# Batch 1's transposes of the quantised activations moved from the tensor engine and PSUM to DMA transposes on the SP queue

A Trainium2 kernel in raw Bass, reviewed for correctness before it was run.

## The reference

~~~python
import numpy as np
import jax
import jax.numpy as jnp
def _softmax(x, axis=-1):
    return jax.nn.softmax(x, axis=axis)
def _gelu(x):
    return jax.nn.gelu(x, approximate=True)
def _silu(x):
    return jax.nn.silu(x)
def _sigmoid(x):
    return jax.nn.sigmoid(x)
def _layernorm(x, axis=-1, eps=1e-05):
    m = jnp.mean(x, axis=axis, keepdims=True)
    v = jnp.var(x, axis=axis, keepdims=True)
    return (x - m) / jnp.sqrt(v + eps)
def _scatter_add(tgt, idx, src, axis=0):
    return tgt.at[idx].add(src)
def _segment_sum(src, seg, n):
    return jax.ops.segment_sum(src, seg, n)
kernel_name = 'mk_flamingo_gated_d1_seqx_r4_0bcec6'
def setup_inputs(seed: int=0):
    np.random.seed(seed)
    _w = jnp.asarray
    def _rec_inputs():
        import jax
        import jax.numpy as jnp
        _rk = jax.random.key(seed)
        x = -0.000125 + 0.9999 * jax.random.normal(jax.random.fold_in(_rk, 1), (2, 512, 1024), jnp.float32)
        _lenS = 512 - jax.random.randint(jax.random.fold_in(_rk, 7), (2,), 0, max(1, 512 // 4) + 1, jnp.int32)
        _lenS2 = 1024 - jax.random.randint(jax.random.fold_in(_rk, 8), (2,), 0, max(1, 1024 // 4) + 1, jnp.int32)
        _ctx_4096P = jax.random.normal(jax.random.fold_in(_rk, 11), (2, 16, 1024), jnp.float32)
        _ctx_4096c = jax.random.dirichlet(jax.random.fold_in(_rk, 511), 0.3 * jnp.ones((16,), jnp.float32), (2, 1024))
        _ctx_4096t = jnp.einsum('bsk,bkd->bsd', _ctx_4096c, _ctx_4096P)
        _ctx_4096t = _ctx_4096t * jax.lax.rsqrt(jnp.mean(jnp.square(_ctx_4096t)) + 1e-12) * 0.953939
        ctx_4096 = -5.72187e-05 + 0.999849 * (_ctx_4096t + 0.3 * jax.random.normal(jax.random.fold_in(_rk, 611), (2, 1024, 1024), jnp.float32))
        _g = jax.random.normal(jax.random.fold_in(_rk, 9001), (2, 1), jnp.float32)
        _g = jnp.sign(_g) * jnp.maximum(jnp.abs(_g), 1.0) + (_g == 0) * 1.0
        g_xattn = _g[0]
        g_ffn = _g[1]
        return (x, ctx_4096, g_xattn, g_ffn)
    x, ctx_4096, g_xattn, g_ffn = _rec_inputs()
    def _L0_xattn_setup():
        import jax, jax.numpy as jnp
        import numpy as np
        QMIN = 0.0
        QMAX = 255.0
        def fake_quant(x, scale, zp):
            s = scale.reshape(())
            z = zp.reshape(())
            q = jnp.clip(jnp.round(x / s + z), QMIN, QMAX)
            return (q - z) * s
        key = jax.random.key(seed)
        k1, k2 = jax.random.split(key)
        B, M, K, N = (4, 512, 1024, 1024)
        x1 = jax.random.normal(k1, (B, M, K), dtype=jnp.float32)
        x2 = jax.random.normal(k2, (B, K, N), dtype=jnp.float32)
        x1_scale = jnp.full((1,), 8.0 / 255.0, dtype=jnp.float32)
        x1_zp = jnp.full((1,), 128.0, dtype=jnp.float32)
        x2_scale = jnp.full((1,), 8.0 / 255.0, dtype=jnp.float32)
        x2_zp = jnp.full((1,), 128.0, dtype=jnp.float32)
        return {'x1': x1, 'x2': x2, 'x1_scale': x1_scale, 'x1_zp': x1_zp, 'x2_scale': x2_scale, 'x2_zp': x2_zp}
    _L0_xattn_all = _L0_xattn_setup()
    _L0_xattn_in = {k: v for k, v in _L0_xattn_all.items() if k in ('x1_scale', 'x1_zp', 'x2_scale', 'x2_zp')}
    del _L0_xattn_all
    def _L0_ffn_setup():
        import jax, jax.numpy as jnp
        import numpy as np
        B, S, D, O, E, R = (4, 512, 1024, 1024, 8, 16)
        SCALING = 32.0 / 16.0
        MAX_THRESHOLD = 0.125
        key = jax.random.key(seed)
        ks = jax.random.split(key, 8)
        return {'x': jax.random.normal(ks[0], (B, S, D), jnp.float32), 'W_base': jax.random.normal(ks[1], (O, D), jnp.float32) * (1.0 / np.sqrt(D)), 'b_base': jax.random.normal(ks[2], (O,), jnp.float32) * 0.02, 'W_gate': jax.random.normal(ks[3], (E, D), jnp.float32) * (1.0 / np.sqrt(D)), 'W_thr': jax.random.normal(ks[4], (D,), jnp.float32) * (1.0 / np.sqrt(D)), 'b_thr': jax.random.normal(ks[5], (1,), jnp.float32) * 0.02, 'A_w': jax.random.normal(ks[6], (E, R, D), jnp.float32) * (1.0 / np.sqrt(D)), 'B_w': jax.random.normal(ks[7], (E, O, R), jnp.float32) * (1.0 / np.sqrt(R))}
    _L0_ffn_all = _L0_ffn_setup()
    _L0_ffn_in = {k: v for k, v in _L0_ffn_all.items() if k in ('W_base', 'b_base', 'W_gate', 'W_thr', 'b_thr', 'A_w', 'B_w')}
    del _L0_ffn_all
    return {'x': x, 'ctx_4096': ctx_4096, 'g_xattn': g_xattn, 'g_ffn': g_ffn, 'L0_xattn_x1_scale': _L0_xattn_in['x1_scale'], 'L0_xattn_x1_zp': _L0_xattn_in['x1_zp'], 'L0_xattn_x2_scale': _L0_xattn_in['x2_scale'], 'L0_xattn_x2_zp': _L0_xattn_in['x2_zp'], 'L0_ffn_W_base': _L0_ffn_in['W_base'], 'L0_ffn_b_base': _L0_ffn_in['b_base'], 'L0_ffn_W_gate': _L0_ffn_in['W_gate'], 'L0_ffn_W_thr': _L0_ffn_in['W_thr'], 'L0_ffn_b_thr': _L0_ffn_in['b_thr'], 'L0_ffn_A_w': _L0_ffn_in['A_w'], 'L0_ffn_B_w': _L0_ffn_in['B_w']}
def reference(x, ctx_4096, g_xattn, g_ffn, L0_xattn_x1_scale, L0_xattn_x1_zp, L0_xattn_x2_scale, L0_xattn_x2_zp, L0_ffn_W_base, L0_ffn_b_base, L0_ffn_W_gate, L0_ffn_W_thr, L0_ffn_b_thr, L0_ffn_A_w, L0_ffn_B_w):
    import jax
    import jax.numpy as jnp
    def _L0_xattn_ref(x1, x2, x1_scale, x1_zp, x2_scale, x2_zp):
        import jax, jax.numpy as jnp
        import numpy as np
        QMIN = 0.0
        QMAX = 255.0
        def fake_quant(x, scale, zp):
            s = scale.reshape(())
            z = zp.reshape(())
            q = jnp.clip(jnp.round(x / s + z), QMIN, QMAX)
            return (q - z) * s
        q1 = fake_quant(x1, x1_scale, x1_zp)
        q2 = fake_quant(x2, x2_scale, x2_zp)
        return jnp.matmul(q1, q2)
    def _L0_ffn_ref(x, W_base, b_base, W_gate, W_thr, b_thr, A_w, B_w):
        import jax, jax.numpy as jnp
        import numpy as np
        B, S, D, O, E, R = (4, 512, 1024, 1024, 8, 16)
        SCALING = 32.0 / 16.0
        MAX_THRESHOLD = 0.125
        base = jnp.einsum('bsd,od->bso', x, W_base) + b_base
        xf = x.reshape(-1, D)
        gate = jax.nn.softmax(xf @ W_gate.T, axis=-1)
        thr = jax.nn.sigmoid(xf @ W_thr + b_thr[0]) * MAX_THRESHOLD
        adapted = gate - thr[:, None]
        selected = (adapted >= 0).astype(x.dtype)
        w = adapted * selected
        wsum = jnp.sum(w, axis=-1, keepdims=True)
        wsum = jnp.where(wsum == 0, jnp.ones_like(wsum), wsum)
        w = w / wsum
        h = jnp.einsum('nd,erd->ner', xf, A_w)
        moe = jnp.einsum('ner,ne,eor->no', h, w, B_w) * SCALING
        return base + moe.reshape(base.shape)
    x = x + jnp.tanh(g_xattn[0]) * _L0_xattn_ref(_layernorm(x, axis=-1), ctx_4096, L0_xattn_x1_scale, L0_xattn_x1_zp, L0_xattn_x2_scale, L0_xattn_x2_zp)
    x = x + jnp.tanh(g_ffn[0]) * _L0_ffn_ref(_layernorm(x, axis=-1), L0_ffn_W_base, L0_ffn_b_base, L0_ffn_W_gate, L0_ffn_W_thr, L0_ffn_b_thr, L0_ffn_A_w, L0_ffn_B_w)
    return x
_drawn_inputs = setup_inputs
def setup_inputs(seed=0):
    import zlib
    import numpy as np
    out = dict(_drawn_inputs(seed))
    spreads = {}
    factors = {'L0_ffn_b_base': 62.626, 'L0_ffn_W_thr': 24.161}
    for name, (base, spread) in spreads.items():
        noise = np.random.default_rng([zlib.crc32(name.encode()), seed]).standard_normal(out[name].shape)
        drawn = base * np.exp(spread * noise) if base else spread * noise
        out[name] = jnp.asarray(drawn.astype(out[name].dtype))
    for name, factor in factors.items():
        out[name] = (out[name] * factor).astype(out[name].dtype)
    return out
~~~

## The kernel before

This version passed the check below.

Parts that the change does not touch are left out, as marked.

~~~python
from contextlib import ExitStack
import concourse.bass as bass
from concourse import mybir
F32 = mybir.dt.float32
F32R = mybir.dt.float32r
BF16 = mybir.dt.bfloat16
FP16 = mybir.dt.float16
U8 = mybir.dt.uint8
ALU = mybir.AluOpType
ACT = mybir.ActivationFunctionType
AX = mybir.AxisListType
P = 128
CENTRE = 128.0
EPS = 1e-5
SCALING = 2.0
MAX_THRESHOLD = 0.125
def gated_block(nc, x, ctx_in, g_x, g_f, x1_scale, x1_zp, x2_scale, x2_zp,
                W_base, b_base, W_gate, W_thr, b_thr, A_w, B_w, out):
    B, S, D = x.shape
    O = W_base.shape[0]
    E, R, _ = A_w.shape
    assert E * R == P and O == D
    KT = D // P
    MT = S // P
    T = B * MT
    H = 512
    NH = D // H
    KH = KT // NH
    CPH = KT // 2
    CPB = NH * CPH
    G = P + E + 1
    GP = G + G % 2
    WC = GP + O
    NP = 3
    step = -(-WC // (2 * NP)) * 2
    piece = [(i * step, min((i + 1) * step, WC)) for i in range(NP)]
    outp = [(max(GP - a, 0), max(a - GP, 0), b - max(a, GP)) for a, b in piece]
    NS = 6
    NW = 2
    NU = 3
    A1_AFTER = 3
    WH = O // P // NH
    OWN_W = 4
# ... lines 44 to 46 left out
    turn_of = {key: n // NS + 1 for n, key in enumerate(chunks)}
    early = [("A", 0, 0), ("A", 0, 1), ("gates", 0, 0)] + [("W", o, i) for o in range(2) for i in range(NH)]
    late = [("W", o, i) for o in range(2, O // P) for i in range(NH)] + [("B", 0, 0), ("B", 0, 1)]
    flips = [("q1", t) for t in range(MT)] + [("rows", 0), ("cols", 0, 0), ("cols", 0, 1)] + early
    flips += [("ln", 0, 0), ("ln", 0, 1)] + late[:3]
    for t in range(T):
        if t == A1_AFTER:
            flips += [("rows", 1), ("cols", 1, 0), ("cols", 1, 1)]
        if t == 0:
            flips += late[3:12]
        if t + 1 < T:
            flips += [("ln", t + 1, 0), ("ln", t + 1, 1)]
        flips += [("hw", t, 0)]
        if t == 0:
            flips += late[12:]
        if t + 2 == A1_AFTER:
            flips += [("q1", MT), ("q1", MT + 1)]
        if t + 1 == A1_AFTER:
            flips += [("q1", MT + 2), ("q1", MT + 3)]
    flip_no = {key: n for n, key in enumerate(flips)}
    flip_bank_of, before_in_bank, last_in_bank = {}, {}, {}
    n_alternate = 0
    for n, key in enumerate(flips):
        if key in early:
            i = (5, 0, 7, 6, 5, 0, 6)[early.index(key)]
        elif key in late:
            i = (5, 3, 7, 4, 5, 3, 4, 5, 3, 4, 5, 3, 4, 5)[late.index(key)]
        elif key[0] == "q1" and key[1] >= MT:
            i = (1, 2, 5, 4)[key[1] - MT]
        else:
            i = 6 + n_alternate % 2
            n_alternate += 1
        flip_bank_of[key] = i
        before_in_bank[key] = last_in_bank.get(i)
        last_in_bank[i] = key
    copies = [k for k in flips if k[0] == "q1"]
    col_sums = [k for k in flips if k[0] == "cols"]
    reads = [k for k in flips if k[0] not in ("q1", "cols")]
    split_keys = [k for k in reads if k[0] != "rows"]
    copy_no = {key: n for n, key in enumerate(copies)}
    read_no = {key: n for n, key in enumerate(reads)}
    split_no = {key: n for n, key in enumerate(split_keys)}
    col_adds = [(0, 0, 1), (0, 1, 1), (0, 0, 2), (0, 0, 3), (0, 1, 2), (0, 1, 3)]
    col_adds += [(1, 1, 0), (1, 1, 1), (1, 1, 2), (1, 0, 0), (1, 1, 3), (1, 0, 1), (1, 0, 2), (1, 0, 3)]
    own_col_adds = [(0, 0, 0), (0, 1, 0)]
    es = ExitStack()
    with es:
        def sb(name, shape, dt=F32):
            return es.enter_context(nc.sbuf_tensor(name, shape, dt))
        def sem(name):
            return es.enter_context(nc.semaphore(name))
# ... lines 98 to 102 left out
        q2u = sb("q2u", [P, NU, 2 * H], U8)
        q1 = sb("q1", [P, 2, D], BF16)
        q1T = sb("q1T", [P, KT, S], BF16)
        WTh = sb("WTh", [P, KT, WC], F32R)
        hw = sb("hw", [P, P])
# ... lines 108 to 114 left out
        ones_h = sb("ones_h", [P, P], FP16)
        colacc = sb("colacc", [P, NH, H], FP16)
        mhalf = sb("mhalf", [P, 1])
        prm = sb("prm", [P, 8])
# ... lines 119 to 124 left out
        with nc.sbuf_tensor("landing", [P, KT * WC + 2 * O + 4 * D], F32) as landing:
# ... lines 126 to 137 left out
        def home(key):
            return own_home[key] if key in own_home else ring[:, slot_of[key], :]
        bank = [es.enter_context(nc.psum_tensor(f"bank{i}", [P, H], F32)) for i in range(8)]
        S1, Z1, S2, Z2, GX, GF, BT_ = [prm[:, i:i + 1] for i in range(7)]
# ... lines 142 to 160 left out
        act_step = sem("act_step")
        s_tanh = sem("s_tanh")
        s_const = sem("s_const")
        bias_scaled = sem("bias_scaled")
        moments = [sem("ln1_moments"), sem("ln2_moments")]
        coefs = [sem("ln1_coefs"), sem("ln2_coefs")]
        q1_affine = sem("q1_affine")
        q1_ready = sem("q1_ready")
        ctx_affine = sem("ctx_affine")
        q2_ready = sem("q2_ready")
        flipped = sem("flipped")
        flip_hi = sem("flip_hi")
        col_added = sem("col_added")
        flip_read = sem("flip_read")
        q1T_copied = sem("q1T_copied")
        prod_ready = sem("prod_ready")
        x1_part = sem("x1_part")
        cols_scaled = sem("cols_scaled")
        cols_added = sem("cols_added")
        row_added = sem("row_added")
        ln_ready = sem("ln_ready")
        g_ready = sem("g_ready")
        max_ready = sem("max_ready")
        exp_ready = sem("exp_ready")
        hw_ready = sem("hw_ready")
        b_regrouped = sem("b_regrouped")
        base_part = sem("base_part")
        xb_ready = sem("xb_ready")
        out_part = sem("out_part")
        gates_loaded = sem("gates_loaded")
        s_stored = sem("s_stored")
# ... lines 192 to 207 left out
        def _(sp):
            def load_x(t):
                b, m = t // MT, t % MT
                sp.dma_start(xs[:, t, :], x[b, m * P:(m + 1) * P, :]).then_inc(x_loaded[t], 16)
            def load_own(key):
                dst, src = source(key)
                sp.dma_start(dst, src).then_inc(own_loaded[key], 16)
            def load(n):
                key = chunks[n]
                if n >= NS:
                    old = chunks[n - NS]
                    if old[0] == "ctx":
                        sp.wait_ge(ctx_affine, old[1] + 1)
                    elif old[0] == "B":
                        sp.wait_ge(b_regrouped, 1)
                    else:
                        last = (old[0], old[1], 0 if old[0] == "gates" else 1)
                        sp.wait_ge(flipped, flip_no[last] + 1)
                s = slot_of[key]
                if key[0] == "gates":
                    sp.dma_start(ring[0:E, s, :], W_gate).then_inc(slot_loaded[s], 16)
                    sp.dma_start(ring[E:E + 1, s, :], W_thr.rearrange("(a d) -> a d", a=1)).then_inc(gates_loaded, 16)
                else:
                    dst, src = source(key)
                    sp.dma_start(dst, src).then_inc(slot_loaded[s], 16)
            for t in range(MT):
                load_x(t)
            for c in range(CPB):
                load_own(("ctx", c))
            for n in range(NS):
                load(n)
            for o in range(OWN_W, O // P):
                load_own(("W", o))
            load_x(MT)
            load_x(MT + 1)
            load(NS)
            sp.dma_start(tb[:, :], b_base.rearrange("(a d) -> a d", a=1).to_broadcast([P, O])).then_inc(s_bias, 16)
            load_x(MT + 2)
            load_x(MT + 3)
            for n in range(NS + 1, len(chunks)):
                load(n)
            for t in range(T):
                b, m = t // MT, t % MT
                if t < T - 1:
                    sp.wait_ge(out_part, NP * (t + 1))
                    sp.dma_start(out[b, m * P:(m + 1) * P, :], xs[:, t, :]).then_inc(s_stored, 16)
                else:
                    for i, (_, c, n) in enumerate(outp):
                        sp.wait_ge(out_part, NP * t + i + 1)
                        sp.dma_start(out[b, m * P:(m + 1) * P, c:c + n], xs[:, t, c:c + n]).then_inc(s_stored, 16)
            sp.wait_ge(s_stored, 16 * (T - 1 + NP))
        def arrived(eng, key):
            if key in own_home:
                eng.wait_ge(own_loaded[key], 16)
                return
            eng.wait_ge(slot_loaded[slot_of[key]], 16 * turn_of[key])
        def split_views(key):
            kind, n, i = key
            src = bank[flip_bank_of[key]]
            if kind == "hw":
                return src[:, 0:P], hwTh[:, :], hwTl[:, :]
            if kind == "ln":
# ... lines 270 to 275 left out
            if kind == "gates":
                s = src[:, 0:KT * 16].rearrange("p (k c) -> p k c", k=KT)[:, :, 0:E + 1]
                return s, WTh[:, :, P:G], WTl[:, :, P:G]
            c0 = 0 if kind == "A" else GP + n * P
            s = src[:, :].rearrange("p (k c) -> p k c", k=KH)
            return s, WTh[:, i * KH:(i + 1) * KH, c0:c0 + P], WTl[:, i * KH:(i + 1) * KH, c0:c0 + P]
# ... lines 282 to 284 left out
        def _(pool):
# ... lines 286 to 301 left out
            def ln_coefs(i, t):
                pool.wait_ge(moments[i], 2 * (t + 1))
                ve, y, c, scale, bias = [cf[:, i, t, n:n + 1] for n in range(5)]
                if i == 0:
# ... lines 306 to 309 left out
                    nc.gpsimd.tensor_scalar(bias, c, scale, Z1, ALU.mult, ALU.add).then_inc(coefs[i], 1)
                else:
                    link(nc.gpsimd.tensor_tensor(scale, ve, mhalf[:, :], ALU.pow))
                    nc.gpsimd.tensor_tensor(bias, c, scale, ALU.mult).then_inc(coefs[i], 1)
            n_add = [0]
            def sum_k(c):
# ... lines 316 to 318 left out
                if k2 == 0:
                    nc.gpsimd.tensor_tensor(colacc[:, h, :], tiles[0], tiles[1], ALU.add).then_inc(col_added, 1)
                    n_add[0] += 1
                else:
                    for tile in tiles:
                        pool.wait_ge(col_added, n_add[0])
                        nc.gpsimd.tensor_tensor(colacc[:, h, :], colacc[:, h, :], tile, ALU.add).then_inc(col_added, 1)
                        n_add[0] += 1
            def add_columns(batch):
                pool.wait_ge(q1_affine, (batch + 1) * MT)
                for b, h, m in [c for c in col_adds if c[0] == batch]:
                    pool.wait_ge(cols_scaled, col_sums.index(("cols", b, h)) + 1)
                    if h == 0:
                        pool.wait_ge(x1_part, b * NH * MT + m + 1)
                    part = xs[:, b * MT + m, h * H:(h + 1) * H]
                    nc.gpsimd.tensor_tensor(part, part, colbc[:, h * H:(h + 1) * H], ALU.add).then_inc(cols_added, 1)
# ... lines 335 to 364 left out
        def _(act):
# ... lines 366 to 369 left out
            def affine_q1(t):
                if t >= 2:
                    act.wait_ge(q1_ready, t - 1)
                act.wait_ge(coefs[0], t + 1)
                nc.scalar.activation(q1u[:, t % 2, :], xs[:, t, :], ACT.Identity, bias=cf[:, 0, t, 4:5],
# ... lines 375 to 392 left out
            def split_hi(key):
                act.wait_ge(flipped, flip_no[key] + 1)
                if key[0] == "ln" and key[1] >= 2:
                    act.wait_ge(base_part, NP * (key[1] - 1))
                if key[0] == "hw" and key[1]:
                    act.wait_ge(base_part, NP * key[1])
                src, hi, _ = split_views(key)
                nc.scalar.copy(hi, src).then_inc(flip_hi, 1)
# ... lines 401 to 444 left out
            for t in range(T):
                if t + 1 == MT:
                    normalise(MT)
                if t == 0:
                    arrived(act, ("B", 0))
                    act.wait_ge(cols_added, NH * MT - len(own_col_adds))
                    act.wait_ge(x1_part, NH * MT)
                    nc.scalar.activation(colbc[:, :].rearrange("p (j e r) -> p e j r", j=8, e=E),
                                         ring[:, slot_of["B", 0], :].rearrange("p (e j r) -> p e j r", e=E, j=8),
# ... lines 454 to 463 left out
                if t == 0:
                    for key in late[12:]:
                        split_hi(key)
                if t + 2 < T and t + 2 != MT:
                    normalise(t + 2)
                if t + 3 == A1_AFTER:
                    affine_q1(MT)
                    affine_q1(MT + 1)
                    affine_ctx(CPB)
                    affine_ctx(CPB + 1)
                    affine_ctx(CPB + 2)
                if t + 2 == A1_AFTER:
                    affine_q1(MT + 2)
                    affine_q1(MT + 3)
                    affine_ctx(CPB + 3)
                    affine_ctx(CPB + 4)
                if t + 1 == A1_AFTER:
                    affine_ctx(CPB + 5)
                    affine_ctx(CPB + 6)
                    affine_ctx(CPB + 7)
                    scale_columns(1, 0)
                    scale_columns(1, 1)
        @block.vector
        def _(dve):
            n_step = [0]
            def link(ins):
                n_step[0] += 1
                ins.then_inc(dve_step, 1)
                dve.wait_ge(dve_step, n_step[0])
            def step(ins):
                n_step[0] += 1
                ins.then_inc(dve_step, 1)
            def copy_q1T(t):
                m = t % MT
                dve.wait_ge(flipped, flip_no["q1", t] + 1)
                if t == MT:
                    dve.wait_ge(prod_ready, NH * MT)
                nc.vector.tensor_copy(q1T[:, :, m * P:(m + 1) * P],
                                      bank[flip_bank_of["q1", t]][:, :].bitcast(BF16).rearrange("p (k c) -> p k c", k=KT)
                                      ).then_inc(q1T_copied, 1)
            def half_stats(i, t, h):
                b, m = t // MT, t % MT
                if i == 0:
                    dve.wait_ge(x_loaded[t], 16)
                else:
                    dve.wait_ge(x1_part, (b * NH + h) * MT + m + 1)
                    if (b, h, m) not in own_col_adds:
                        dve.wait_ge(cols_added, col_adds.index((b, h, m)) + 1)
                nc.vector.bn_stats(st[:, t, h, :], xs[:, t, h * H:(h + 1) * H]).then_inc(dve_step, 1)
                n_step[0] += 1
            def ln_moments(i, t, halves=range(NH)):
                for h in halves:
                    half_stats(i, t, h)
                ln_inputs(i, t)
            def ln_inputs(i, t):
                dve.wait_ge(dve_step, n_step[0])
                mean, var = mv[:, i, t, 0:1], mv[:, i, t, 1:2]
                link(nc.vector.bn_aggr(mv[:, i, t, :], st[:, t, :, :].rearrange("p a b -> p (a b)")))
                nc.vector.tensor_scalar(cf[:, i, t, 0:1], var, EPS, None, ALU.add).then_inc(moments[i], 1)
                nc.vector.tensor_scalar(cf[:, i, t, 2:3], mean, -1.0, None, ALU.mult).then_inc(moments[i], 1)
            def round_q1(t):
                dve.wait_ge(q1_affine, t + 1)
                if t >= 2:
                    dve.wait_ge(flipped, flip_no["q1", t - 2] + 1)
                nc.vector.tensor_scalar(q1[:, t % 2, :], q1u[:, t % 2, :], -CENTRE, None, ALU.add).then_inc(q1_ready, 1)
            def round_ctx(c):
                b, h, k2 = c // CPB, c % CPB // CPH, c % CPH
                dve.wait_ge(ctx_affine, c + 1)
                q = q2[:, 2 * k2:2 * k2 + 2, h * H:(h + 1) * H]
                if b:
                    dve.wait_ge(prod_ready, NH * MT)
                nc.vector.tensor_scalar(q, q2u[:, c % NU, :].rearrange("p (k n) -> p k n", k=2),
                                        -CENTRE, None, ALU.add).then_inc(q2_ready, 1)
            def row_term(b):
                dve.wait_ge(flipped, flip_no["rows", b] + 1)
                nc.vector.tensor_scalar(rt[:, b * MT:(b + 1) * MT], bank[flip_bank_of["rows", b]][:, 0:MT], RROW, BROW,
                                        ALU.mult, ALU.add).then_inc(flip_read, 1)
            def add_product(b, h, m):
                n = (b * NH + h) * MT + m
                dve.wait_ge(prod_ready, n + 1)
                if h and (b, h, m) not in own_col_adds:
                    dve.wait_ge(cols_added, col_adds.index((b, h, m)) + 1)
                part = xs[:, b * MT + m, h * H:(h + 1) * H]
                nc.vector.scalar_tensor_tensor(out=part, in0=bank[prod_bank(h, m)][:, :], scalar=CA, in1=part,
                                               op0=ALU.mult, op1=ALU.add).then_inc(x1_part, 1)
            def add_column(b, h, m):
                dve.wait_ge(cols_scaled, col_sums.index(("cols", b, h)) + 1)
                if h == 0:
                    dve.wait_ge(x1_part, b * NH * MT + m + 1)
                part = xs[:, b * MT + m, h * H:(h + 1) * H]
                link(nc.vector.tensor_tensor(part, part, colbc[:, h * H:(h + 1) * H], ALU.add))
            def split_lo(key):
                dve.wait_ge(flip_hi, split_no[key] + 1)
                src, hi, lo = split_views(key)
                nc.vector.tensor_tensor(lo, src, hi.bitcast(F32), ALU.subtract).then_inc(flip_read, 1)
            def gate_max(t):
                j = t % 2
                dve.wait_ge(g_ready, t + 1)
                nc.vector.tensor_reduce(gt[:, j, 1:2], bank[3 * j][:, P:P + E], AX.X, ALU.max,
                                        negate=True).then_inc(max_ready, 1)
            def gate_weights(t):
                j = t % 2
                g = gt[:, j, :]
                dve.wait_ge(exp_ready, 2 * t + 1)
                link(nc.vector.tensor_scalar(g[:, 3:4], g[:, 2:3], 1.0, 1.0 / MAX_THRESHOLD, ALU.add, ALU.mult))
                dve.wait_ge(exp_ready, 2 * (t + 1))
                link(nc.vector.reciprocal(g[:, 5:7], g[:, 3:5]))
                link(nc.vector.scalar_tensor_tensor(out=g[:, 16:16 + E], in0=g[:, 8:8 + E], scalar=g[:, 6:7],
# ... lines 572 to 577 left out
                if t:
                    dve.wait_ge(flipped, flip_no["hw", t - 1, 0] + 1)
                nc.vector.scalar_tensor_tensor(out=hw[:, :].rearrange("p (e r) -> p e r", e=E),
                                               in0=bank[3 * j][:, 0:P].rearrange("p (e r) -> p e r", e=E),
# ... lines 582 to 584 left out
            def finish(t):
                j = t % 2
                dve.wait_ge(xb_ready, t + 1)
                for i, (a, c, n) in enumerate(outp):
                    dve.wait_ge(base_part, NP * t + i + 1)
                    part = xs[:, t, c:c + n]
                    nc.vector.scalar_tensor_tensor(out=part, in0=bank[3 * j + i][:, a:a + n], scalar=TGF, in1=part,
                                                   op0=ALU.mult, op1=ALU.add).then_inc(out_part, 1)
            ln_moments(0, 0)
            ln_moments(0, 1)
            dve.wait_ge(scales_copied, 1)
            nc.vector.reciprocal(R1, S1).then_inc(s_recip, 1)
            nc.vector.reciprocal(R2, S2).then_inc(s_recip, 1)
# ... lines 598 to 600 left out
            round_q1(1)
            copy_q1T(0)
            round_ctx(0)
            copy_q1T(1)
            round_q1(2)
            round_ctx(1)
            copy_q1T(2)
            round_q1(3)
            round_ctx(2)
            copy_q1T(3)
            link(nc.vector.tensor_scalar(D1, Z1, -1.0, CENTRE, ALU.mult, ALU.add))
            link(nc.vector.tensor_scalar(D2, Z2, -1.0, CENTRE, ALU.mult, ALU.add))
            link(nc.vector.tensor_tensor(SS, S1, S2, ALU.mult))
            dve.wait_ge(s_tanh, 2)
            link(nc.vector.tensor_tensor(CA, SS, TGX, ALU.mult))
            nc.vector.tensor_tensor(D1C, CA, D1, ALU.mult).then_inc(s_const, 1)
            dve.wait_ge(s_const, 1)
            link(nc.vector.tensor_tensor(RROW, CA, D2, ALU.mult))
            link(nc.vector.tensor_tensor(Z1D, RROW, D1, ALU.mult))
# ... lines 620 to 634 left out
            split_lo(early[2])
            split_lo(early[3])
            add_product(0, 1, 1)
            for key in early[4:]:
                split_lo(key)
            add_product(0, 1, 2)
            split_lo(("ln", 0, 0))
            split_lo(("ln", 0, 1))
            add_product(0, 1, 3)
            for key in late[:3]:
                split_lo(key)
            ln_moments(1, 1)
            for key in late[3:10]:
                split_lo(key)
            for t in range(T):
                if t + 1 == A1_AFTER:
                    copy_q1T(MT)
                    copy_q1T(MT + 1)
                gate_max(t)
                gate_weights(t)
                if t == 0:
                    for key in late[10:12]:
                        split_lo(key)
                if t + 1 < T:
                    split_lo(("ln", t + 1, 0))
                    split_lo(("ln", t + 1, 1))
                split_lo(("hw", t, 0))
                if t == 0:
                    ln_moments(1, 2)
                    for key in late[12:]:
                        split_lo(key)
                    ln_moments(0, MT)
                    ln_moments(0, MT + 1)
                    ln_moments(1, 3)
                if t == A1_AFTER:
                    for m in range(1, MT):
                        ln_moments(1, MT + m)
                if t == 0:
                    ln_moments(0, MT + 2)
                if t + 2 == A1_AFTER:
                    ln_moments(0, MT + 3)
                    round_q1(MT)
                    round_q1(MT + 1)
                    round_ctx(CPB)
                    round_ctx(CPB + 1)
                    round_ctx(CPB + 2)
                if t + 1 == A1_AFTER:
                    round_q1(MT + 3)
                    round_ctx(CPB + 3)
                    round_ctx(CPB + 4)
                    round_ctx(CPB + 5)
                    copy_q1T(MT + 2)
                    copy_q1T(MT + 3)
                finish(t)
                if t + 2 == A1_AFTER:
                    round_q1(MT + 2)
                if t + 1 == A1_AFTER:
                    round_ctx(CPB + 6)
                    row_term(1)
                    round_ctx(CPB + 7)
                    add_product(1, 0, 0)
                    add_product(1, 0, 1)
                    add_product(1, 0, 2)
                    add_product(1, 0, 3)
                    add_product(1, 1, 0)
                    add_product(1, 1, 1)
                    add_product(1, 1, 2)
                    ln_moments(1, MT)
                    add_product(1, 1, 3)
        @block.tensor
        def _(pe):
            mm = nc.tensor.matmul
            def flip_bank(key):
                old = before_in_bank[key]
                if old and old in copy_no:
                    pe.wait_ge(q1T_copied, copy_no[old] + 1)
                elif old in col_sums:
                    pe.wait_ge(cols_scaled, col_sums.index(old) + 1)
                elif old:
                    pe.wait_ge(flip_read, read_no[old] + 1)
                return bank[flip_bank_of[key]]
            def flip_q1(t):
                pe.wait_ge(q1_ready, t + 1)
                pb = flip_bank(("q1", t))[:, :].bitcast(BF16)
                for k in range(KT):
                    ins = nc.tensor.transpose(pb[:, k * P:(k + 1) * P], q1[:, t % 2, k * P:(k + 1) * P], idb[:, :])
                ins.then_inc(flipped, 1)
            def row_sums(b):
                pe.wait_ge(q1T_copied, (b + 1) * MT)
                pb = flip_bank(("rows", b))
                for m in range(MT):
                    for k in range(KT):
                        ins = mm(pb[:, m:m + 1], q1T[:, k, m * P:(m + 1) * P], ones_b[:, 0:1],
                                 start=(k == 0), stop=(k == KT - 1))
                ins.then_inc(flipped, 1)
            def product_step(h, m, k):
                return mm(bank[prod_bank(h, m)][:, :], q1T[:, k, m * P:(m + 1) * P],
                          q2[:, k, h * H:(h + 1) * H], start=(k == 0), stop=(k == KT - 1))
            def product_chunk(k2, tiles):
                pe.wait_ge(q2_ready, k2 + 1)
                for m in tiles:
                    pe.wait_ge(q1T_copied, m + 1)
                    for k in (2 * k2, 2 * k2 + 1):
                        ins = product_step(0, m, k)
                    if k == KT - 1:
                        ins.then_inc(prod_ready, 1)
            def first_half(after_chunk):
                b = 1
                for k2 in range(CPH):
                    pe.wait_ge(q2_ready, b * NH * CPH + k2 + 1)
                    for m in range(MT):
                        if k2 == 0:
                            pe.wait_ge(q1T_copied, b * MT + (1 if m == 0 else MT))
                        if k2 == 0 and m == 3:
                            pe.wait_ge(out_part, NP * (A1_AFTER - 1) + 1)
                        for k in (2 * k2, 2 * k2 + 1):
                            ins = product_step(0, m, k)
                        if k == KT - 1:
                            ins.then_inc(prod_ready, 1)
                    if k2 in after_chunk:
                        after_chunk[k2]()
            def second_half(b, after_tile):
                for k2 in range(CPH):
                    pe.wait_ge(q2_ready, (b * NH + 1) * CPH + k2 + 1)
                    if b == 0:
                        column_step(1, k2)
                    for m in range(2):
                        for k in (2 * k2, 2 * k2 + 1):
                            ins = product_step(1, m, k)
                        if k == KT - 1:
                            ins.then_inc(prod_ready, 1)
                    if k2 == 2 and 0 in after_tile:
                        after_tile[0]()
                for m in range(1, MT):
                    if m >= 2:
                        pe.wait_ge(x1_part, b * NH * MT + m - 1)
                        for k in range(KT):
                            ins = product_step(1, m, k)
                        ins.then_inc(prod_ready, 1)
                    if m in after_tile:
                        after_tile[m]()
            def column_step(h, k2):
                pb = flip_bank(("cols", 0, h)) if k2 == 0 else bank[flip_bank_of["cols", 0, h]]
                pe.wait_ge(q2_ready, h * CPH + k2 + 1)
                for k in (2 * k2, 2 * k2 + 1):
# ... lines 780 to 782 left out
            def column_sums(h):
                pb = flip_bank(("cols", 1, h))
                pe.wait_ge(col_added, (h + 1) * (KT - 1))
                mm(pb[:, :], ones_h[:, :], colacc[:, h, :], start=True, stop=True).then_inc(flipped, 1)
            def flip_weight(key):
                if key[0] == "gates":
                    flip_gates()
                elif key[0] == "B":
                    flip_B(key[2])
                else:
                    flip_weights(*key)
            def flip_weights(kind, n, i):
# ... lines 795 to 818 left out
            def flip_ln(t):
                pe.wait_ge(ln_ready, t + 1)
                s = work[:, t % NW, :]
                for i in range(NH):
                    pb = flip_bank(("ln", t, i))
                    for k in range(KH):
# ... lines 825 to 827 left out
            def combined(t, i, weights=(), middle=None):
# ... lines 829 to 832 left out
                for k in range(KT):
# ... lines 834 to 836 left out
                    ins = mm(o, lo, WTh[:, k, a:b], start=False, stop=(k == KT - 1), skip_group_check=True)
                    if weights and k == 1:
                        pe.wait_ge(x1_part, NH * MT)
                    if weights and k:
                        flip_weight(weights.pop(0))
                    if middle and k == KT // 2:
                        middle()
                if i == 0:
# ... lines 845 to 849 left out
            def moe(t, pieces):
                j = t % 2
                pe.wait_ge(flip_read, read_no[late[-1] if t == 0 else ("hw", t, 0)] + 1)
                hi, lo = hwTh[:, :], hwTl[:, :]
                for i in pieces:
                    a, c, n = outp[i]
                    o = bank[3 * j + i][:, a:a + n]
                    mm(o, hi, BTh[:, c:c + n], start=False, stop=False, skip_group_check=True)
                    mm(o, hi, BTl[:, c:c + n], start=False, stop=False, skip_group_check=True)
                    mm(o, lo, BTh[:, c:c + n], start=False, stop=True, skip_group_check=True).then_inc(base_part, 1)
            def keep_busy(n):
                for _ in range(n):
                    mm(bank[1][:, 0:P], idb[:, :], idb[:, :], start=True, stop=True)
            def flip_early(a, b):
                pe.wait_ge(x1_part, MT)
# ... lines 865 to 867 left out
            pe.wait_ge(s_scales, 4 * 16)
            mm(bank[1][:, 256:260], ones_row[:, :], prow[:, 0:4], start=True, stop=True).then_inc(scales_spread, 1)
            pe.wait_ge(s_param, 3 * 16)
            mm(bank[2][:, 0:3], ones_row[:, :], prow[:, 4:7], start=True, stop=True).then_inc(params_spread, 1)
            pe.wait_ge(s_ident, 3 + 2 * (GP > G))
            pe.wait_ge(coefs[0], 1)
            keep_busy(32)
            flip_q1(0)
            keep_busy(6)
            flip_q1(1)
            keep_busy(6)
            product_chunk(0, (0, 1))
            flip_q1(2)
            product_chunk(1, (0, 1))
            flip_q1(3)
            product_chunk(0, (2, 3))
            row_sums(0)
# ... lines 885 to 892 left out
            flip_weight(late[0])
            pe.wait_ge(x1_part, NH * MT - 1)
            flip_weight(late[1])
            flip_weight(late[2])
            pe.wait_ge(flip_read, read_no[early[5]] + 1)
            for t in range(T):
                if t == A1_AFTER:
                    first_half({0: lambda: (row_sums(1), column_sums(0))})
                    pe.wait_ge(out_part, NP * t)
                    column_sums(1)
                    second_half(1, {})
                    pe.wait_ge(x1_part, 2 * NH * MT - 1)
                if t >= 2:
                    pe.wait_ge(out_part, NP * (t - 1))
                if t == 1:
                    pe.wait_ge(flip_read, read_no[late[-1]] + 1)
                pe.wait_ge(flip_read, read_no["ln", t, 1] + 1)
                combined(t, 0, late[3:10] if t == 0 else ())
                if t == 0:
                    for key in late[10:12]:
                        flip_weight(key)
                if t + 1 < T:
                    flip_ln(t + 1)
                if t == 0:
                    pe.wait_ge(flip_read, read_no[late[5]] + 1)
                if t == A1_AFTER:
                    pe.wait_ge(x1_part, 2 * NH * MT)
                if t + 1 == A1_AFTER:
                    pe.wait_ge(q1T_copied, MT + 2)
                combined(t, 1)
                flip_hw(t)
                if t == 0:
                    pe.wait_ge(flip_read, read_no[late[11]] + 1)
                if t == 0:
                    combined(t, 2, late[12:])
                else:
                    combined(t, 2, middle=lambda: moe(t, (0, 1)))
                if t + 2 == A1_AFTER or t + 1 == A1_AFTER:
                    pe.wait_ge(out_part, NP * t)
                    first = 2 * MT - 2 * (A1_AFTER - t)
                    flip_q1(first)
                    flip_q1(first + 1)
                moe(t, (0, 1, 2) if t == 0 else (2,))
_INS = ['x', 'ctx_4096', 'g_xattn', 'g_ffn', 'L0_xattn_x1_scale', 'L0_xattn_x1_zp', 'L0_xattn_x2_scale',
        'L0_xattn_x2_zp', 'L0_ffn_W_base', 'L0_ffn_b_base', 'L0_ffn_W_gate', 'L0_ffn_W_thr', 'L0_ffn_b_thr',
        'L0_ffn_A_w', 'L0_ffn_B_w']
def kernel(**inputs):
    import numpy as _np
    import concourse.bacc as _bacc
    from concourse import mybir as _mybir
    from concourse.bass_utils import run_bass_kernel_spmd as _run
    nc = _bacc.Bacc("TRN2", target_bir_lowering=False, num_devices=1)
    arrays, args = {}, []
    for name in _INS:
        a = _np.ascontiguousarray(inputs[name])
        arrays[f"in_{name}_dram"] = a
        args.append(nc.dram_tensor(f"in_{name}_dram", a.shape, _mybir.dt.from_np(a.dtype), kind="ExternalInput").ap())
    shape = inputs['x'].shape
    args.append(nc.dram_tensor("out_0_dram", shape, _mybir.dt.float32, kind="ExternalOutput").ap())
# ... lines 952 to 955 left out
~~~

## The change

The second batch's four q1 tiles are transposed into `q1T` by crossbar DMA transposes issued from SP, in place of PE transposes into PSUM followed by vector copies. This takes 32 transposes and their bank waits off the PE stream, and four PSUM copies off the vector engine, during the gated phase of the first batch. Each row tile gets its own completion semaphore. The product, the row sums and the reuse of the two `q1` buffers wait on those semaphores.

~~~diff
--- before.py
+++ after.py
@@ -58,22 +58,16 @@
             flips += [("ln", t + 1, 0), ("ln", t + 1, 1)]
         flips += [("hw", t, 0)]
         if t == 0:
             flips += late[12:]
-        if t + 2 == A1_AFTER:
-            flips += [("q1", MT), ("q1", MT + 1)]
-        if t + 1 == A1_AFTER:
-            flips += [("q1", MT + 2), ("q1", MT + 3)]
     flip_no = {key: n for n, key in enumerate(flips)}
     flip_bank_of, before_in_bank, last_in_bank = {}, {}, {}
     n_alternate = 0
     for n, key in enumerate(flips):
         if key in early:
             i = (5, 0, 7, 6, 5, 0, 6)[early.index(key)]
         elif key in late:
             i = (5, 3, 7, 4, 5, 3, 4, 5, 3, 4, 5, 3, 4, 5)[late.index(key)]
-        elif key[0] == "q1" and key[1] >= MT:
-            i = (1, 2, 5, 4)[key[1] - MT]
         else:
             i = 6 + n_alternate % 2
             n_alternate += 1
         flip_bank_of[key] = i
@@ -172,8 +166,9 @@
         flip_hi = sem("flip_hi")
         col_added = sem("col_added")
         flip_read = sem("flip_read")
         q1T_copied = sem("q1T_copied")
+        q1_transposed = [sem(f"q1_transposed{m}") for m in range(MT)]
         prod_ready = sem("prod_ready")
         x1_part = sem("x1_part")
         cols_scaled = sem("cols_scaled")
         cols_added = sem("cols_added")
@@ -229,8 +224,14 @@
                     sp.dma_start(ring[E:E + 1, s, :], W_thr.rearrange("(a d) -> a d", a=1)).then_inc(gates_loaded, 16)
                 else:
                     dst, src = source(key)
                     sp.dma_start(dst, src).then_inc(slot_loaded[s], 16)
+            def transpose_q1(t):
+                m = t % MT
+                sp.wait_ge(q1_ready, t + 1)
+                if m == 0:
+                    sp.wait_ge(prod_ready, NH * MT)
+                sp.dma_start(q1T[:, :, m * P:(m + 1) * P], q1[:, t % 2, :], transpose=True).then_inc(q1_transposed[m], 16)
             for t in range(MT):
                 load_x(t)
             for c in range(CPB):
                 load_own(("ctx", c))
@@ -250,8 +251,14 @@
                 b, m = t // MT, t % MT
                 if t < T - 1:
                     sp.wait_ge(out_part, NP * (t + 1))
                     sp.dma_start(out[b, m * P:(m + 1) * P, :], xs[:, t, :]).then_inc(s_stored, 16)
+                    if t + 3 == A1_AFTER:
+                        transpose_q1(MT)
+                        transpose_q1(MT + 1)
+                        transpose_q1(MT + 2)
+                    if t + 2 == A1_AFTER:
+                        transpose_q1(MT + 3)
                 else:
                     for i, (_, c, n) in enumerate(outp):
                         sp.wait_ge(out_part, NP * t + i + 1)
                         sp.dma_start(out[b, m * P:(m + 1) * P, c:c + n], xs[:, t, c:c + n]).then_inc(s_stored, 16)
@@ -495,10 +502,8 @@
                 ins.then_inc(dve_step, 1)
             def copy_q1T(t):
                 m = t % MT
                 dve.wait_ge(flipped, flip_no["q1", t] + 1)
-                if t == MT:
-                    dve.wait_ge(prod_ready, NH * MT)
                 nc.vector.tensor_copy(q1T[:, :, m * P:(m + 1) * P],
                                       bank[flip_bank_of["q1", t]][:, :].bitcast(BF16).rearrange("p (k c) -> p k c", k=KT)
                                       ).then_inc(q1T_copied, 1)
             def half_stats(i, t, h):
@@ -522,9 +527,11 @@
                 nc.vector.tensor_scalar(cf[:, i, t, 0:1], var, EPS, None, ALU.add).then_inc(moments[i], 1)
                 nc.vector.tensor_scalar(cf[:, i, t, 2:3], mean, -1.0, None, ALU.mult).then_inc(moments[i], 1)
             def round_q1(t):
                 dve.wait_ge(q1_affine, t + 1)
-                if t >= 2:
+                if t >= MT + 2:
+                    dve.wait_ge(q1_transposed[t - 2 - MT], 16)
+                elif t >= 2:
                     dve.wait_ge(flipped, flip_no["q1", t - 2] + 1)
                 nc.vector.tensor_scalar(q1[:, t % 2, :], q1u[:, t % 2, :], -CENTRE, None, ALU.add).then_inc(q1_ready, 1)
             def round_ctx(c):
                 b, h, k2 = c // CPB, c % CPB // CPH, c % CPH
@@ -646,11 +653,8 @@
             ln_moments(1, 1)
             for key in late[3:10]:
                 split_lo(key)
             for t in range(T):
-                if t + 1 == A1_AFTER:
-                    copy_q1T(MT)
-                    copy_q1T(MT + 1)
                 gate_max(t)
                 gate_weights(t)
                 if t == 0:
                     for key in late[10:12]:
@@ -682,10 +686,8 @@
                     round_q1(MT + 3)
                     round_ctx(CPB + 3)
                     round_ctx(CPB + 4)
                     round_ctx(CPB + 5)
-                    copy_q1T(MT + 2)
-                    copy_q1T(MT + 3)
                 finish(t)
                 if t + 2 == A1_AFTER:
                     round_q1(MT + 2)
                 if t + 1 == A1_AFTER:
@@ -719,9 +721,13 @@
                 for k in range(KT):
                     ins = nc.tensor.transpose(pb[:, k * P:(k + 1) * P], q1[:, t % 2, k * P:(k + 1) * P], idb[:, :])
                 ins.then_inc(flipped, 1)
             def row_sums(b):
-                pe.wait_ge(q1T_copied, (b + 1) * MT)
+                if b == 0:
+                    pe.wait_ge(q1T_copied, MT)
+                else:
+                    for done in q1_transposed:
+                        pe.wait_ge(done, 16)
                 pb = flip_bank(("rows", b))
                 for m in range(MT):
                     for k in range(KT):
                         ins = mm(pb[:, m:m + 1], q1T[:, k, m * P:(m + 1) * P], ones_b[:, 0:1],
@@ -743,9 +749,9 @@
                 for k2 in range(CPH):
                     pe.wait_ge(q2_ready, b * NH * CPH + k2 + 1)
                     for m in range(MT):
                         if k2 == 0:
-                            pe.wait_ge(q1T_copied, b * MT + (1 if m == 0 else MT))
+                            pe.wait_ge(q1_transposed[m], 16)
                         if k2 == 0 and m == 3:
                             pe.wait_ge(out_part, NP * (A1_AFTER - 1) + 1)
                         for k in (2 * k2, 2 * k2 + 1):
                             ins = product_step(0, m, k)
@@ -916,23 +922,16 @@
                 if t == 0:
                     pe.wait_ge(flip_read, read_no[late[5]] + 1)
                 if t == A1_AFTER:
                     pe.wait_ge(x1_part, 2 * NH * MT)
-                if t + 1 == A1_AFTER:
-                    pe.wait_ge(q1T_copied, MT + 2)
                 combined(t, 1)
                 flip_hw(t)
                 if t == 0:
                     pe.wait_ge(flip_read, read_no[late[11]] + 1)
                 if t == 0:
                     combined(t, 2, late[12:])
                 else:
                     combined(t, 2, middle=lambda: moe(t, (0, 1)))
-                if t + 2 == A1_AFTER or t + 1 == A1_AFTER:
-                    pe.wait_ge(out_part, NP * t)
-                    first = 2 * MT - 2 * (A1_AFTER - t)
-                    flip_q1(first)
-                    flip_q1(first + 1)
                 moe(t, (0, 1, 2) if t == 0 else (2,))
 _INS = ['x', 'ctx_4096', 'g_xattn', 'g_ffn', 'L0_xattn_x1_scale', 'L0_xattn_x1_zp', 'L0_xattn_x2_scale',
         'L0_xattn_x2_zp', 'L0_ffn_W_base', 'L0_ffn_b_base', 'L0_ffn_W_gate', 'L0_ffn_W_thr', 'L0_ffn_b_thr',
         'L0_ffn_A_w', 'L0_ffn_B_w']
~~~

## The check

The check is the build for the chip, then a run in the instruction-level simulator with its race detector on. The run must end, and the outputs must be finite and agree with the reference within bounds. The ways it can end:

A. it passes
B. a data race: two accesses to the same memory (SBUF, PSUM or DRAM) that nothing orders, a PSUM bank conflict among them
C. a semaphore race: a wait that different increments can meet, or an increment or clear that is not ordered with a wait and can change what the wait sees
D. deadlock or hang: instructions wait on each other for ever, whether the build finds the cycle, the simulator stops, or the run times out
E. NaN or inf turns up in an output or on the way
F. wrong values: finite, but they differ from the reference by more than the check allows
G. a read of memory that was never written or still holds another tile's data, or an access out of bounds
H. the build refuses the kernel: no space, an operand or instruction that the hardware rules do not allow, or a check of the builder such as low-precision accumulation
I. the chip stops the program with an error

## The review, before the run

Sizes: MT=4, KT=8, T=8, NP=3, A1_AFTER=3, so the moved tiles are t=4..7.

**`q1` (two slots).** DVE writes the tiles in the order 4, 5, 6, 7. `round_q1(4)` and `(5)` run in trip 1, `(6)` after `finish(1)`, and `(7)` in trip 2. So `sp.wait_ge(q1_ready, t + 1)` names the right write. Slot reuse for tiles 6 and 7 waits on `q1_transposed[t - 2 - MT]`, which is indices 0 and 1, the DMAs that read those slots. Tiles 4 and 5 still wait on the PE flips of tiles 2 and 3. Safe.

**`q1T`.** The old contents are read by batch 0's products and `row_sums(0)`. `sp.wait_ge(prod_ready, NH * MT)` before the first transpose is the wait DVE used before, and the later transposes follow it on SP. On the reading side, `first_half` waits on `q1_transposed[m]` before touching tile m. `row_sums(1)` waits on all four, and the second half follows on PE. Safe.

**Semaphore counts.** Each `q1_transposed[m]` receives one DMA of 16 and is awaited at 16. No two DMAs in flight share a semaphore, so no partial count can be mistaken for completion. The DMA skill page advises one semaphore per in-flight slot.

**Flip bookkeeping.** The four removed keys had fixed banks and did not advance `n_alternate`, so every other bank stays as it was. No later flip used banks 1, 2, 4 or 5, so `before_in_bank` of the rest is unchanged. `flipped` loses four increments and `flip_no` loses the same four positions. The remaining `copy_q1T` calls cover tiles 0..3 only.

**PSUM after the removed waits.** This is the first doubtful place. The old `pe.wait_ge(out_part, NP * t)` at t=2 also proved that `finish(1)` had left banks 3, 4 and 5. The old waits imply that `first_half` uses these for m=0..2, with bank 0 for m=3.
- The new `q1_transposed[0]` and `q2_ready >= 9` do not prove it, since both producers precede `finish(1)` on DVE.
- `moe(2, ...)` on PE still waits `flip_read` for `("hw", 2, 0)`. DVE performs that split in trip 2, after `finish(1)`. DVE is in order, so the bank reads are over before PE reaches `first_half`.
- Bank 0 keeps `out_part >= 7`.
- Banks 1 and 2 at t=2 keep `out_part >= 3`. The dropped `q1T_copied` wait only protected flips that no longer exist.

**Deadlock.** SP finishes all loads first. By the visible sizes the last of them should need only `ctx_affine` counts reached in ACT trip 0.
- SP then waits `out_part >= 3`, issues transposes 4 and 5 once DVE trip 1 has rounded them, and waits for tile 6.
- DVE rounds tile 6 after `finish(1)`, needing of the transposes only transpose 4, which is already issued.
- SP next needs `out_part >= 6`, already given, and issues transpose 7 after `round_q1(7)`, which needs of the transposes only transpose 5.
- No engine waits on a store in between. There is no cycle.

**Transpose operands.** This place deserves the least trust. The call is `sp.dma_start(q1T[:, :, m * P:(m + 1) * P], q1[:, t % 2, :], transpose=True)`. It turns a `[128, 1024]` source into a `[128, 8, 128]` destination whose blocks are 512 elements apart.
- The DMA skill page's limits hold: HWDGE queue, SBUF destination, 2-byte dtype, partition count a multiple of 16. Slice offsets are multiples of 256 bytes.
- Destination partitions come from dim 0.
- The product needs `q1T[p, k, c] = q1[c, 128k + p]`, the natural 128-column blocking. A builder that accepted only two-dimensional outputs would refuse it, and another blocking would give wrong sums. No line shown settles this.

**Crossbar exclusivity.** All four transposes are on SP, and no other transposing DMA is visible, so the corruption between two transposing streams does not arise.

**Numerics.** The values are integers in [-128, 127], exact in bf16, and a transpose does not round.

Chances: A 60%, B 10%, C 3%, D 4%, E 1%, F 8%, G 2%, H 11%, I 1%.

Forecast: A

## The result

The version passed the check. It also gave the right result on a Trainium2 chip.

## An earlier try

An earlier version of this change failed with a semaphore race:

~~~text
SemaphoreRace: DVE (I-920) waits for semaphore $155 q1_transposed >= 16, which can be met by SP (I-102) (incremented it to 16) and also by SP (I-104) (incremented it to 32): on hardware the wait may pass after either.
~~~

From that version to this one:

~~~diff
--- before.py
+++ after.py
@@ -161,19 +161,19 @@
         q1_affine = sem("q1_affine")
         q1_ready = sem("q1_ready")
         ctx_affine = sem("ctx_affine")
         q2_ready = sem("q2_ready")
         flipped = sem("flipped")
         flip_hi = sem("flip_hi")
         col_added = sem("col_added")
         flip_read = sem("flip_read")
         q1T_copied = sem("q1T_copied")
-        q1_transposed = sem("q1_transposed")
+        q1_transposed = [sem(f"q1_transposed{m}") for m in range(MT)]
         prod_ready = sem("prod_ready")
         x1_part = sem("x1_part")
         cols_scaled = sem("cols_scaled")
         cols_added = sem("cols_added")
         row_added = sem("row_added")
         ln_ready = sem("ln_ready")
         g_ready = sem("g_ready")
         max_ready = sem("max_ready")
         exp_ready = sem("exp_ready")
@@ -224,19 +224,19 @@
                     sp.dma_start(ring[E:E + 1, s, :], W_thr.rearrange("(a d) -> a d", a=1)).then_inc(gates_loaded, 16)
                 else:
                     dst, src = source(key)
                     sp.dma_start(dst, src).then_inc(slot_loaded[s], 16)
             def transpose_q1(t):
                 m = t % MT
                 sp.wait_ge(q1_ready, t + 1)
                 if m == 0:
                     sp.wait_ge(prod_ready, NH * MT)
-                sp.dma_start(q1T[:, :, m * P:(m + 1) * P], q1[:, t % 2, :], transpose=True).then_inc(q1_transposed, 16)
+                sp.dma_start(q1T[:, :, m * P:(m + 1) * P], q1[:, t % 2, :], transpose=True).then_inc(q1_transposed[m], 16)
             for t in range(MT):
                 load_x(t)
             for c in range(CPB):
                 load_own(("ctx", c))
             for n in range(NS):
                 load(n)
             for o in range(OWN_W, O // P):
                 load_own(("W", o))
             load_x(MT)
@@ -523,19 +523,19 @@
             def ln_inputs(i, t):
                 dve.wait_ge(dve_step, n_step[0])
                 mean, var = mv[:, i, t, 0:1], mv[:, i, t, 1:2]
                 link(nc.vector.bn_aggr(mv[:, i, t, :], st[:, t, :, :].rearrange("p a b -> p (a b)")))
                 nc.vector.tensor_scalar(cf[:, i, t, 0:1], var, EPS, None, ALU.add).then_inc(moments[i], 1)
                 nc.vector.tensor_scalar(cf[:, i, t, 2:3], mean, -1.0, None, ALU.mult).then_inc(moments[i], 1)
             def round_q1(t):
                 dve.wait_ge(q1_affine, t + 1)
                 if t >= MT + 2:
-                    dve.wait_ge(q1_transposed, 16 * (t - 2 - MT + 1))
+                    dve.wait_ge(q1_transposed[t - 2 - MT], 16)
                 elif t >= 2:
                     dve.wait_ge(flipped, flip_no["q1", t - 2] + 1)
                 nc.vector.tensor_scalar(q1[:, t % 2, :], q1u[:, t % 2, :], -CENTRE, None, ALU.add).then_inc(q1_ready, 1)
             def round_ctx(c):
                 b, h, k2 = c // CPB, c % CPB // CPH, c % CPH
                 dve.wait_ge(ctx_affine, c + 1)
                 q = q2[:, 2 * k2:2 * k2 + 2, h * H:(h + 1) * H]
                 if b:
                     dve.wait_ge(prod_ready, NH * MT)
@@ -719,19 +719,20 @@
                 pe.wait_ge(q1_ready, t + 1)
                 pb = flip_bank(("q1", t))[:, :].bitcast(BF16)
                 for k in range(KT):
                     ins = nc.tensor.transpose(pb[:, k * P:(k + 1) * P], q1[:, t % 2, k * P:(k + 1) * P], idb[:, :])
                 ins.then_inc(flipped, 1)
             def row_sums(b):
                 if b == 0:
                     pe.wait_ge(q1T_copied, MT)
                 else:
-                    pe.wait_ge(q1_transposed, 16 * MT)
+                    for done in q1_transposed:
+                        pe.wait_ge(done, 16)
                 pb = flip_bank(("rows", b))
                 for m in range(MT):
                     for k in range(KT):
                         ins = mm(pb[:, m:m + 1], q1T[:, k, m * P:(m + 1) * P], ones_b[:, 0:1],
                                  start=(k == 0), stop=(k == KT - 1))
                 ins.then_inc(flipped, 1)
             def product_step(h, m, k):
                 return mm(bank[prod_bank(h, m)][:, :], q1T[:, k, m * P:(m + 1) * P],
                           q2[:, k, h * H:(h + 1) * H], start=(k == 0), stop=(k == KT - 1))
@@ -743,19 +744,19 @@
                         ins = product_step(0, m, k)
                     if k == KT - 1:
                         ins.then_inc(prod_ready, 1)
             def first_half(after_chunk):
                 b = 1
                 for k2 in range(CPH):
                     pe.wait_ge(q2_ready, b * NH * CPH + k2 + 1)
                     for m in range(MT):
                         if k2 == 0:
-                            pe.wait_ge(q1_transposed, 16 * (m + 1))
+                            pe.wait_ge(q1_transposed[m], 16)
                         if k2 == 0 and m == 3:
                             pe.wait_ge(out_part, NP * (A1_AFTER - 1) + 1)
                         for k in (2 * k2, 2 * k2 + 1):
                             ins = product_step(0, m, k)
                         if k == KT - 1:
                             ins.then_inc(prod_ready, 1)
                     if k2 in after_chunk:
                         after_chunk[k2]()
             def second_half(b, after_tile):
~~~

## Why

The version holds because each removed ordering either lost its purpose or still has another path, and because each transpose DMA now has its own semaphore. The sizes are MT=4, NH=2, NP=3, T=8 and A1_AFTER=3.

**Semaphores.** The earlier try decides this place. It put all four transposes on one semaphore, and DVE waited with `dve.wait_ge(q1_transposed, 16 * (t - 2 - MT + 1))`, which is 16 for tile 6. SP issues the transposes in the order 4, 5, 6, 7. The first brings the count to 16 and the second to 32.

Nothing makes SP wait for tile 4's transpose before it issues tile 5's. Both can therefore be in flight, and increments from both can make up the 16. The detector reported that either DMA's increment can meet the wait: "which can be met by SP (I-102) (incremented it to 16) and also by SP (I-104) (incremented it to 32)".

The Trainium skill, "DMA: Bandwidth & Descriptors", explains it: the engines of a DMA finish independently and each posts its own part of the increment. While two DMAs in flight share a semaphore, a count below their joint total does not show that the first one's data has landed. If the wait passed too early, `round_q1(6)` would overwrite `q1` slot 0 while tile 4's transpose still read it. What the earlier try would do on a chip was not run.

Now `.then_inc(q1_transposed[m], 16)` gives each semaphore one DMA, and every wait on it is at 16. `row_sums(1)` waits on all four in turn.

**`q1` slots.** DVE rounds tiles 4 and 5 in trip 1 before `finish(1)`, tile 6 after `finish(1)`, and tile 7 in trip 2. `q1_ready >= t + 1` therefore names the right write. Tiles 6 and 7 reuse the slots of tiles 4 and 5, and `dve.wait_ge(q1_transposed[t - 2 - MT], 16)` names those two DMAs.

**`q1T` overwrite.** `sp.wait_ge(prod_ready, NH * MT)` holds the first transpose until batch 0's eight products are complete, and the later transposes follow it on SP. The before version had this wait on DVE. A second path gives the same order: `round_q1(4)` follows `add_product(0, 1, 3)` on DVE, which waits for `prod_ready` at 8, and SP waits on `q1_ready` for tile 4.

**PSUM.** The deleted `pe.wait_ge(out_part, NP * t)` at t=2 also proved that `finish(1)` had finished reading banks 3 to 5. `prod_bank` is left out, but the remaining waits fit a first half that uses these banks for m=0 to 2.

Another path remains. `moe(2, ...)` precedes `first_half` on PE and waits on `flip_read` for `("hw", 2, 0)`. DVE does that split in trip 2, after `finish(1)`. For m=2 there is a second path, since tile 6 is rounded only after `finish(1)`. For m=3 the line `pe.wait_ge(out_part, NP * (A1_AFTER - 1) + 1)` stays.

**Flip tables.** The four removed keys had fixed banks and did not advance `n_alternate`. `flipped` loses the same four positions as `flip_no`, so the later thresholds still match.

**Layout.** The product needs `q1T[p, k, c] = q1[c, 128k + p]`. The build accepted the three-dimensional destination, and the result agreed with the reference in the simulator and on the chip, so the DMA transpose gives this blocking.

The evidence does not settle which of the remaining PSUM paths the detector relied on, nor whether the change saves time.

## On a chip

A simulator pass leaves open whether the chip's crossbar transpose writes the same blocking; the chip run, which gave the right result, answers that for this kernel. Interference between transposing streams in flight together can, as the skill page says, corrupt silently. In the code shown only SP issues DMA transposes, so that case does not arise there.

## The review in hindsight

The forecast was right. The deciding step was "No two DMAs in flight share a semaphore, so no partial count can be mistaken for completion", which rules out the very fault that stopped the earlier try.

The review also asked what the deleted `out_part` wait had protected besides the flips. It found the `flip_read` wait inside `moe(2, ...)` as the remaining path, where it could have stopped at the visible purpose of the deleted line. It missed that for m=2 the new chain orders the banks by itself, because `round_q1(6)` follows `finish(1)`; this changes nothing in the conclusion.

It gave its least trust to the transpose operands and said that no line shown settled the blocking. That was a fair doubt, and the run closed it.

## What to carry to other kernels

When work moves from a compute engine to DMAs that can be in flight together, do not carry over waits for part of a running count on one semaphore. A compute engine's increments can be counted in order, but two DMAs in flight can fill a partial count together, so give each its own semaphore and wait for its full 16, or wait for their joint total. For every wait that goes away with the old path, ask what else it ordered, such as the last readers of a PSUM bank or of the destination buffer, and find the line that still orders it.
